# A change to a kernel

A Trainium2 kernel in Tile. Each change is traced through the code before it is run; then its result is given, and at the end why.

## The inputs

From the reference program:

~~~python
kernel_name = 'mk_macaron_d1_jaxref_r8_1e36f4'
~~~

The reference program's inputs, by name, type and shape:

~~~text
L0_attn_x: float32 [8, 512, 128]
L0_attn_Q: float32 [16, 64, 128]
L0_attn_K: float32 [16, 64, 128]
L0_attn_VO: float32 [16, 128, 128]
L0_ffn_qweights: int32 [6, 128, 128]
L0_ffn_scales: float32 [6, 128, 8]
L0_ffn_biases: float32 [6, 128]
L0_ffn_lora_a: float32 [6, 32, 128]
L0_ffn_lora_b: float32 [6, 128, 32]
L0_ffn_ln_gamma: float32 [3, 128]
L0_ffn_ln_beta: float32 [3, 128]
~~~

## The kernel

This version passes the check below.

~~~python
import math
from contextlib import ExitStack
import concourse.bass as bass
import concourse.tile as tile
from concourse import mybir
from concourse.bass import ts
from concourse.masks import make_identity
from concourse._compat import with_exitstack
F32 = mybir.dt.float32
I32 = mybir.dt.int32
AF = mybir.ActivationFunctionType
ALU = mybir.AluOpType
AX = mybir.AxisListType
@with_exitstack
def kernel_body(
    ctx: ExitStack,
    tc: tile.TileContext,
    x: bass.AP,
    wq: bass.AP,
    wk: bass.AP,
    vo: bass.AP,
    qweights: bass.AP,
    scales: bass.AP,
    biases: bass.AP,
    lora_a: bass.AP,
    lora_b: bass.AP,
    ln_gamma: bass.AP,
    ln_beta: bass.AP,
    out: bass.AP,
):
    nc = tc.nc
    B, T, D = x.shape
    H, R, _ = wq.shape
    NL = qweights.shape[0]
    NB = NL // 2
    NG = scales.shape[2]
    GROUP = D // NG
    LR = lora_a.shape[1]
    P = 128
    NC = T // P
    Q4 = P // 32
    EPS = 1e-5
    HP = H // 2
    SUP = 32.0
    assert 2 * R == P and H % 2 == 0
    assert D == P and T == NC * P == 512
    const = ctx.enter_context(tc.tile_pool(name="const", bufs=1))
    work = ctx.enter_context(tc.tile_pool(name="work", bufs=3))
    small = ctx.enter_context(tc.tile_pool(name="small", bufs=8))
    psum = ctx.enter_context(tc.tile_pool(name="psum", bufs=1, space=bass.MemoryType.PSUM))
    def bank(name, tag):
        return psum.tile([P, NC, P], F32, tag=tag, name=name, bufs=1)
    ident = const.tile([P, P], F32, name="ident")
    make_identity(nc, ident)
    mhalf = const.tile([P, NC], F32, name="mhalf")
    nc.gpsimd.memset(mhalf, -0.5)
    vecs = const.tile([P, D], F32, name="vecs")
    nc.gpsimd.memset(vecs, 0.0)
    dummy = const.tile([P, 4], F32, name="dummy")
    nc.gpsimd.memset(dummy, 0.0)
    xs = [const.tile([P, NC, D], F32, name=f"x{b}") for b in range(B)]
    def load_x(b):
        nc.sync.dma_start(out=xs[b], in_=x[b].rearrange("(p c) d -> p c d", c=NC))
    q_i = const.tile([P, NL, D], I32, name="q_i")
    qk_sb = work.tile([P, 2, HP, D], F32, tag="eT", name="qk_sb", bufs=3)
    q_sb, k_sb = qk_sb[:, 0, :, :], qk_sb[:, 1, :, :]
    sc = const.tile([P, NL, NG], F32, name="sc")
    la = const.tile([LR, NL, D], F32, name="la")
    lb = const.tile([P, NL, LR], F32, name="lb")
    bias_bc = const.tile([P, NB, D], F32, name="bias_bc")
    vo_sb = const.tile([P, H, D], F32, name="vo_sb")
    groups = [(0, 2), (2, NL)]
    def load_q(l0, l1):
        nc.scalar.dma_start(
            out=q_i[:, l0:l1, :], in_=qweights.rearrange("l o d -> o l d")[:, l0:l1, :]
        )
    load_x(0)
    nc.scalar.dma_start(out=sc, in_=scales.rearrange("l o g -> o l g"))
    load_q(*groups[0])
    nc.sync.dma_start(out=lb, in_=lora_b.rearrange("l o r -> o l r"))
    nc.sync.dma_start(out=la, in_=lora_a.rearrange("l r d -> r l d"))
    load_q(*groups[1])
    nc.sync.dma_start(out=vecs[0:NL, :], in_=biases)
    nc.sync.dma_start(out=vecs[NL : NL + NB, :], in_=ln_gamma)
    nc.sync.dma_start(out=vecs[NL + NB : NL + 2 * NB, :], in_=ln_beta)
    nc.sync.dma_start(out=q_sb, in_=wq.rearrange("(g two) r d -> (two r) g d", two=2))
    nc.sync.dma_start(out=k_sb, in_=wk.rearrange("(g two) r d -> (two r) g d", two=2))
    nc.scalar.dma_start(
        out=bias_bc,
        in_=biases.rearrange("(k two) d -> two k d", two=2)[0].partition_broadcast(P),
    )
    load_x(1)
    load_x(2)
    nc.sync.dma_start(out=vo_sb, in_=vo.rearrange("h d e -> d h e"))
    for b in range(3, B):
        load_x(b)
    tasks = []
    def at(t, fn, *args):
        tasks.append((t, len(tasks), fn, args))
    def run_tasks():
        for _, _, fn, args in sorted(tasks, key=lambda x: x[:2]):
            fn(*args)
        tasks.clear()
    block = nc.cur_bb.bb.instructions
    begin = len(block)
    def table(fn):
        nc.scalar.activation(dummy[:, 0:1], dummy[:, 1:2], fn)
    warm = {}
    def busy(n):
        for _ in range(n):
            nc.tensor.transpose(warm["p"], ident, ident)
    def idle_bank(tag):
        if tag == "scores":
            p = psum.tile([P, 2, T], F32, tag=tag, name=f"warm_{tag}", bufs=2)
            warm["p"] = p[:, 0, :P]
        else:
            warm["p"] = bank(f"warm_{tag}", tag)[:, 0, :]
    cols = const.tile([P, NL + 2 * NB], F32, name="cols")
    ncol = NL + 2 * NB
    beta_at = NL + NB
    def columns():
        pt = bank("pt_cols", "g1")
        nc.tensor.transpose(pt[:, 0, :ncol], vecs[:ncol, :], ident[:ncol, :ncol])
        nc.scalar.copy(cols, pt[:, 0, :ncol])
    w = const.tile([P, NL, NG, GROUP], F32, name="w")
    wf = w.rearrange("p l g k -> p l (g k)")
    lbT = const.tile([LR, NL, P], F32, name="lbT")
    wT = const.tile([P, NL, P], F32, name="wT")
    class Weights:
        def __init__(self, l0, l1):
            self.l0, self.l1, self.n = l0, l1, l1 - l0
        def dequantized(self):
            l = slice(self.l0, self.l1)
            nc.vector.tensor_scalar(wf[:, l, :], q_i[:, l, :], 1.0 / 7.5, -1.0, ALU.mult, ALU.add)
            nc.vector.tensor_tensor(
                w[:, l], w[:, l],
                sc[:, l, :].unsqueeze(3).to_broadcast([P, self.n, NG, GROUP]), ALU.mult,
            )
        def lora_turn(self):
            self.pt = pt = bank(f"pt_lb{self.l0}", "acc1")
            for l in range(self.n):
                nc.tensor.transpose(pt[:LR, l, :], lb[:, self.l0 + l, :], ident)
        def lora_keep(self):
            nc.vector.tensor_copy(lbT[:, self.l0 : self.l1, :], self.pt[:LR, : self.n, :])
        def lora(self):
            self.pl = bank(f"pl{self.l0}", "acc1")
            for l in range(self.n):
                nc.tensor.matmul(
                    self.pl[:, l, :], lhsT=lbT[:, self.l0 + l, :], rhs=la[:, self.l0 + l, :],
                    start=True, stop=True,
                )
        def add(self):
            l = slice(self.l0, self.l1)
            nc.vector.tensor_tensor(wf[:, l, :], wf[:, l, :], self.pl[:, : self.n, :], ALU.add)
        def turn(self):
            pt = bank(f"pt_w{self.l0}", "acc1")
            for l in range(self.n):
                nc.tensor.transpose(pt[:, l, :], wf[:, self.l0 + l, :], ident)
            nc.scalar.copy(wT[:, self.l0 : self.l1, :], pt[:, : self.n, :])
    qT_w = const.tile([P, HP, P], F32, name="qT_w")
    kT_w = const.tile([P, HP, P], F32, name="kT_w")
    def projection_weights(src, dst, g0, scale, nm, t, t_keep):
        def turn():
            pt = bank(f"pt_{nm}{g0}", "acc1")
            for j in range(NC):
                nc.tensor.transpose(pt[:, j, :], src[:, g0 + j, :], ident)
            at_keep.append(pt)
        at_keep = []
        at(t, turn)
        at(t_keep, lambda: nc.scalar.mul(dst[:, g0 : g0 + NC, :], at_keep[0], scale))
    def transposed(src, name, tag):
        n = src.shape[1]
        p = bank(name, tag)
        for c in range(n):
            nc.tensor.transpose(p[:, c, :], src[:, c, :], ident)
        return p[:, :n, :]
    class Norm:
        def __init__(self, src, name, tag):
            self.src, self.name, self.tag = src, name, tag
        def stats(self):
            n = self.n = self.src.shape[1]
            st = small.tile([P, NC, 6], F32, tag="st", name=f"st_{self.name}")
            self.mv = small.tile([P, NC, 2], F32, tag="mv", name=f"mv_{self.name}")
            for c in range(n):
                nc.vector.bn_stats(out=st[:, c, :], in_=self.src[:, c, :])
            for c in range(n):
                nc.vector.bn_aggr(out=self.mv[:, c, :], in_=st[:, c, :])
        def root(self):
            n = self.n
            self.rstd = rstd = small.tile([P, NC], F32, tag="rstd", name=f"rstd_{self.name}")
            nc.gpsimd.tensor_scalar(rstd[:, :n], self.mv[:, :n, 1], EPS, None, ALU.add)
            nc.gpsimd.tensor_tensor(rstd[:, :n], rstd[:, :n], mhalf[:, :n], ALU.pow)
        def scale(self):
            z = work.tile([P, NC, D], F32, tag="z", name=f"z_{self.name}")
            for c in range(self.n):
                nc.vector.tensor_scalar(
                    z[:, c, :], self.src[:, c, :], self.mv[:, c, 0:1],
                    self.rstd[:, c : c + 1],
                    ALU.subtract, ALU.mult,
                )
            self.z = z[:, : self.n, :]
        def turn(self):
            self.p = transposed(self.z, f"p_{self.name}", self.tag)
    hTs = {}
    class Block:
        def __init__(self, f, k, b, tag):
            self.k, self.b, self.tag, self.name = k, b, tag, f"{f}_{k}_{b}"
        def first(self):
            self.py = bank(f"py{self.name}", self.tag)
            for c in range(NC):
                nc.tensor.matmul(
                    self.py[:, c, :], lhsT=hTs[self.b][:, c, :], rhs=wT[:, 2 * self.k, :],
                    start=True, stop=True,
                )
        def biased(self):
            y = work.tile([P, NC, D], F32, tag="y", name=f"y{self.name}")
            nc.vector.tensor_tensor(
                y, self.py, bias_bc[:, self.k, :].unsqueeze(1).to_broadcast([P, NC, D]), ALU.add
            )
            self.norm = Norm(y, self.name, self.tag)
            self.norm.stats()
        def root(self):
            self.norm.root()
        def scale(self):
            self.norm.scale()
        def turn(self):
            self.norm.turn()
        def gelu(self):
            k = self.k
            self.aT = work.tile([P, NC, P], F32, tag="aT", name=f"aT{self.name}")
            nc.scalar.activation(
                self.aT, self.norm.p, AF.Gelu,
                bias=cols[:, beta_at + k : beta_at + k + 1],
                scale=cols[:, NL + k : NL + k + 1],
            )
        def second(self):
            self.po = bank(f"po{self.name}", self.tag)
            nc.tensor.matmul(
                self.po, lhsT=wT[:, 2 * self.k + 1, :], rhs=self.aT, start=True, stop=True
            )
        def add(self):
            i = 2 * self.k + 1
            nc.vector.scalar_tensor_tensor(
                hTs[self.b], self.po, cols[:, i : i + 1], hTs[self.b], ALU.add, ALU.add
            )
    def ffn_start(n, f, b):
        hTs[b] = work.tile([P, NC, P], F32, tag="hT", name=f"hT{f}_{b}", bufs=4)
        nc.scalar.copy(hTs[b], n.p)
    def ffn_add(f, b, tag):
        ph = transposed(hTs[b], f"ph{f}_{b}", tag)
        nc.vector.scalar_tensor_tensor(xs[b], ph, 0.5, xs[b], ALU.mult, ALU.add)
        if f == 1:
            store(b)
    class Part:
        def __init__(self, f, b, c0, c1, tag):
            self.b, self.c = b, slice(c0, c1)
            self.n, self.tag, self.name = c1 - c0, tag, f"{f}_{b}_{c0}"
        def norm(self, src, kind):
            self.nm = Norm(src, f"{kind}{self.name}", self.tag)
            self.nm.stats()
        def root(self):
            self.nm.root()
        def scale(self):
            self.nm.scale()
        def turn(self):
            self.nm.turn()
        def start(self):
            h = work.tile([P, NC, P], F32, tag="hT", name=f"hT{self.name}", bufs=4)
            self.hT = h[:, : self.n, :]
            nc.scalar.copy(self.hT, self.nm.p)
        def bias(self, k):
            h = psum.tile([P, 2, T], F32, tag="scores", name=f"py{k}_{self.name}", bufs=2)
            self.py = h[:, 0, : self.n * D].rearrange("p (c d) -> p c d", c=self.n)
            nc.tensor.matmul(
                self.py, lhsT=ident[:, 2 * k : 2 * k + 1].to_broadcast([P, P]),
                rhs=vecs.unsqueeze(1).to_broadcast([P, self.n, D]),
                start=True, stop=False,
            )
        def first(self, k):
            for c in range(self.n):
                nc.tensor.matmul(
                    self.py[:, c, :], lhsT=self.hT[:, c, :], rhs=wT[:, 2 * k, :],
                    start=False, stop=c == self.n - 1,
                )
        def block_norm(self, k):
            self.norm(self.py, f"b{k}_")
        def gelu(self, k):
            a = work.tile([P, NC, P], F32, tag="aT", name=f"aT{k}_{self.name}")
            self.aT = a[:, : self.n, :]
            nc.scalar.activation(
                self.aT, self.nm.p, AF.Gelu,
                bias=cols[:, beta_at + k : beta_at + k + 1],
                scale=cols[:, NL + k : NL + k + 1],
            )
        def second(self, k):
            self.po = bank(f"po{k}_{self.name}", self.tag)[:, : self.n, :]
            nc.tensor.matmul(
                self.po, lhsT=wT[:, 2 * k + 1, :], rhs=self.aT, start=True, stop=True
            )
        def add(self, k):
            i = 2 * k + 1
            nc.vector.scalar_tensor_tensor(
                self.hT, self.po, cols[:, i : i + 1], self.hT, ALU.add, ALU.add
            )
        def end(self):
            self.ph = transposed(self.hT, f"ph{self.name}", self.tag)
        def sum(self):
            x = xs[self.b][:, self.c, :]
            nc.vector.scalar_tensor_tensor(x, self.ph, 0.5, x, ALU.mult, ALU.add)
    def lay_parts(f, b, times, t_block, lag, idle, then):
        HB, LAG = 5.5, 2.55
        for i in range(2):
            m = Part(f, b, 2 * i, 2 * i + 2, f"g{i}")
            for t, fn in zip(times[i], (
                lambda m=m: (m.norm(xs[b][:, m.c, :], "n"), m.root()), m.scale, m.turn, m.start,
                lambda m=m: m.bias(0),
            )):
                at(t, fn)
            for k in range(NB):
                t = t_block + HB * k + (0, lag if k == 0 else LAG)[i]
                at(t, m.first, k)
                at(t + 0.6, m.block_norm, k)
                at(t + 1.3, m.root)
                at(t + 2.5, m.scale)
                at(t + 3.0, m.turn)
                at(t + 3.6, m.gelu, k)
                at(t + 4.25, m.second, k)
                if k + 1 < NB:
                    at(t + 4.3, m.bias, k + 1)
                at(t + 5.0, m.add, k)
                if i == 0:
                    for dt, n in ((0.6, 3), (2.0, 2), (3.4, idle[k]), (4.9, 2)):
                        at(t + dt, busy, n)
            t = t_block + HB * NB + LAG * i
            at(t, m.end)
            at(t + 0.4, m.sum)
            then(m, t)
    def exp_again():
        table(AF.Exp)
    TURNS = B * HP // 2
    class Unit:
        def __init__(self, f, b):
            self.f, self.b, self.tag = f, b, f"g{f}"
            self.n = Norm(xs[b], f"n{f}_{b}", self.tag)
        def lay_start(self, times, tag=None):
            if tag:
                self.tag = self.n.tag = tag
            for at_n, (fn, *args) in zip(times, (
                (self.n.stats,), (self.n.root,), (self.n.scale,), (self.n.turn,),
                (ffn_start, self.n, self.f, self.b),
            )):
                at(at_n, fn, *args)
        def lay_blocks(self, s, i, other={}):
            for k in range(NB):
                m = Block(self.f, k, self.b, self.tag)
                for x, fn in zip(other.get(("first", k)) or T_FIRST[s % 4][i], (
                    m.first, m.biased, m.root, m.scale
                )):
                    at(s * SUP + x, fn)
                s += 1
                for x, fn in zip(other.get(("second", k)) or (
                    17.65 + 0.1 * i, 22.0 + 0.1 * i, 26.0, 25.4 + 0.8 * i, 26.3 + 0.8 * i
                ), (m.turn, m.gelu, exp_again, m.second, m.add)):
                    if x:
                        at(s * SUP + x, fn)
            at(
                s * SUP + other.get("end", 31.5 if s % 4 == 0 else 28.8),
                ffn_add, self.f, self.b, self.tag,
            )
    xTs, accs = {}, {}
    def lay_attn_input(b, t):
        n = Norm(xs[b], f"an{b}", "g0")
        def keep():
            xTs[b] = work.tile([P, NC, P], F32, tag="xT", name=f"axT{b}", bufs=2)
            nc.scalar.copy(xTs[b], n.p)
        at(t - SUP + 29.3, n.stats)
        at(t + 0.2, n.root)
        at(t + 4.7, n.scale)
        at(t + 17.65, n.turn)
        at(t + 17.8, keep)
    T_SCORES = (0.2, 1.05, 5.35, 6.2, 10.5, 11.35, 15.65, 16.5)
    T_MAX = (1.15, 2.3, 6.3, 7.45, 11.45, 12.6, 16.6, 17.75)
    T_EXP = (2.4, 3.8, 7.6, 9.0, 12.7, 14.1, 17.9, 19.3)
    T_INV = (3.9, 5.3, 8.65, 10.3, 14.15, 15.4, 20.1, 20.6)
    T_POOL = (4.0, 5.4, 9.2, 10.4, 14.2, 15.5, 20.15, 20.65)
    T_ACT = (5.3, 5.9, 10.4, 11.0, 15.5, 16.1, 20.7, 21.3)
    T_TURN = (8.7, 10.4, 14.2, 15.5, 18.9, 20.5, 21.9, 23.2)
    T_EARLY, T_LATE = (28.9, 29.7, 32.3, 35.6), (31.4, 32.0, 33.8, 36.0)
    T_FIRST = (
        (T_EARLY, None), (T_EARLY, (24.2, 25.0, 26.8, 35.5)), (None, T_EARLY),
        ((25.5, 26.5, 28.5, 35.5), T_EARLY), (T_EARLY, T_LATE),
    )
    class Pair:
        def __init__(self, n):
            self.n, self.b, self.g = n, n // HP, n % HP
            self.name = f"{self.b}_{self.g}"
            self.last = n == B * HP - 1
        def qk_tile(self):
            self.qk = work.tile([P, 2, T], F32, tag="qk", name=f"qk{self.name}", bufs=2)
        def project(self, i, tag):
            if i == 0:
                self.qk_tile()
            self.pg = bank(f"p{'qk'[i]}{self.name}", tag)
            nc.tensor.matmul(
                self.pg, lhsT=(qT_w, kT_w)[i][:, self.g, :], rhs=xTs[self.b],
                start=True, stop=True,
            )
            pg = self.pg
            return lambda: nc.scalar.copy(self.qk[:, i, :], pg.rearrange("p c q -> p (c q)"))
        def lay_project(self, i, tag, t, t_keep):
            done = []
            at(t, lambda: done.append(self.project(i, tag)))
            at(t_keep, lambda: done[0]())
        def project_both(self):
            self.qk_tile()
            self.pg = psum.tile([P, 2, T], F32, tag="scores", name=f"pqk{self.name}", bufs=2)
            for i in range(2):
                nc.tensor.matmul(
                    self.pg[:, i, :], lhsT=(qT_w, kT_w)[i][:, self.g, :], rhs=xTs[self.b],
                    start=True, stop=True,
                )
        def keep_both(self):
            nc.scalar.copy(self.qk, self.pg)
        def project_part(self, j, i, tag):
            pg = bank(f"p{'qk'[j]}{self.name}_{i}", tag)[:, :2, :]
            nc.tensor.matmul(
                pg, lhsT=(qT_w, kT_w)[j][:, self.g, :], rhs=xTs[self.b][:, 2 * i : 2 * i + 2, :],
                start=True, stop=True,
            )
            nc.scalar.copy(self.qk[:, j, ts(i, T // 2)], pg.rearrange("p c q -> p (c q)"))
        def v_tile(self):
            self.v = work.tile([P, NC, 2, D], F32, tag="v", name=f"v{self.name}", bufs=3)
        def value(self, p, c):
            nc.tensor.matmul(
                p, lhsT=xTs[self.b][:, c, :], rhs=vo_sb[:, 2 * self.g : 2 * self.g + 2, :],
                start=True, stop=True,
            )
        def values(self):
            self.v_tile()
            self.pv = psum.tile([P, NC, 2, D], F32, tag="scores", name=f"pv{self.name}", bufs=2)
            for c in range(NC):
                self.value(self.pv[:, c, :, :], c)
        def keep_values(self):
            for c in (0, NC // 2):
                nc.scalar.copy(self.v[:, c : c + NC // 2], self.pv[:, c : c + NC // 2])
        def lay_half_values(self, i, tag, t, t_keep):
            p = []
            def products():
                if i == 0:
                    self.v_tile()
                p.append(bank(f"pv{self.name}_{i}", tag))
                for c in range(2):
                    self.value(p[0][:, 2 * c : 2 * c + 2, :], 2 * i + c)
            at(t, products)
            at(t_keep, lambda: nc.scalar.copy(
                self.v[:, 2 * i : 2 * i + 2, :, :].rearrange("p c h d -> p (c h) d"), p[0]
            ))
        def scores(self, c):
            if c == 0:
                self.nm = small.tile([P, NC, 2], F32, tag="nm", name=f"nm{self.name}")
                self.den = small.tile([P, NC, 2], F32, tag="den", name=f"den{self.name}")
                self.rden = small.tile([P, NC, 2], F32, tag="rden", name=f"rden{self.name}")
                self.ps, self.e = {}, {}
            ps = psum.tile([P, 2, T], F32, tag="scores", name=f"ps{self.name}_{c}", bufs=2)
            for j in range(2):
                rows = slice(j * R, (j + 1) * R)
                nc.tensor.matmul(
                    ps[:, j, :], lhsT=self.qk[rows, 0, ts(c, P)], rhs=self.qk[rows, 1, :],
                    start=True, stop=True,
                )
            self.ps[c] = ps
        def maxima(self, c):
            nc.vector.tensor_reduce(self.nm[:, c, :], self.ps[c], AX.X, ALU.max, negate=True)
        def exps(self, c):
            e = work.tile([P, 2, T], F32, tag="e", name=f"e{self.name}_{c}", bufs=4)
            for j in range(2):
                nc.scalar.activation(
                    e[:, j, :], self.ps[c][:, j, :], AF.Exp,
                    bias=self.nm[:, c, j : j + 1], accum_out=self.den[:, c, j : j + 1],
                )
            self.e[c] = e
        def inverse(self, c):
            nc.vector.reciprocal(self.rden[:, c, :], self.den[:, c, :])
        def divide(self, c, j, engine):
            e, r = self.e[c][:, j, :], self.rden[:, c, j : j + 1]
            if engine == "pool":
                nc.gpsimd.tensor_scalar(e, e, r, None, ALU.mult)
            else:
                nc.scalar.activation(e, e, AF.Copy, scale=r)
        def turn(self, c):
            if c == 0:
                self.tr = work.tile(
                    [P, Q4, 2 * NC, NC, 32], F32, tag="tr", name=f"tr{self.name}", bufs=2
                )
            nc.vector.transpose(
                self.tr[:, :, :, c, :],
                self.e[c].rearrange("p h (k j r) -> p j (h k) r", j=Q4, r=32),
            )
        def exchange(self):
            self.eT = work.tile(
                [P, Q4, 2 * NC, P], F32, tag="eT", name=f"eT{self.name}", bufs=3
            )
            for s in range(Q4):
                for i in range(Q4):
                    j = (i + s) % Q4
                    queue = nc.scalar if self.last and i % 2 else nc.sync
                    queue.dma_start(
                        out=self.eT[32 * j : 32 * (j + 1), i, :, :].rearrange("p a q -> p (a q)"),
                        in_=self.tr[32 * i : 32 * (i + 1), j, :, :, :].rearrange(
                            "p a c r -> p (a c r)"
                        ),
                    )
        def attend(self, j, k, tiles):
            first = self.g == 0 and j == 0 and k == 0
            if first:
                accs[self.b] = [
                    psum.tile([P, T], F32, tag=f"acc{i}", name=f"acc{i}_{self.b}", bufs=1)
                    for i in range(2)
                ]
            end = self.g == HP - 1 and k == NC - 1
            for i in range(tiles):
                rows = slice(i * P // tiles, (i + 1) * P // tiles)
                nc.tensor.matmul(
                    accs[self.b][i], lhsT=self.v[rows, k, j, :],
                    rhs=self.eT[rows, :, j * NC + k, :], start=first,
                    stop=end and (j == 1 or i == 1)
                    or self.b == B - 1 and i == 1 and self.g == HP - 3 and j == 0 and k == NC - 1,
                )
    def by_chunks(p, n=NC):
        return p.rearrange("p (i c q) -> p i c q", i=Q4, q=32)
    def attn_copy(b, a):
        a.append(work.tile([P, T], F32, tag="a", name=f"a{b}", bufs=1))
        nc.scalar.copy(a[0], accs[b][1])
    def attn_add(b, a):
        oT = work.tile([P, NC, P], F32, tag="oT", name=f"oT{b}", bufs=2)
        nc.vector.tensor_tensor(
            oT.rearrange("p c (i q) -> p i c q", q=32), by_chunks(accs[b][0]), by_chunks(a[0]),
            ALU.add,
        )
        def turn():
            po = transposed(oT, f"pot{b}", "acc1")
            nc.vector.tensor_tensor(xs[b], xs[b], po, ALU.add)
        return turn
    def lay_last_sum(b, t, times):
        for i in range(2):
            c = slice(2 * i, 2 * i + 2)
            oT = work.tile([P, NC, P], F32, tag="oT", name=f"oT{b}_{i}", bufs=2)[:, :2, :]
            p = []
            at(t, lambda i=i, c=c, oT=oT: (nc.scalar.copy if i else nc.vector.tensor_copy)(
                oT.rearrange("p c (i q) -> p i c q", q=32), by_chunks(accs[b][0])[:, :, c, :],
            ))
            at(t + times[i][0], lambda i=i, oT=oT, p=p: p.append(
                transposed(oT, f"pot{b}_{i}", f"g{i}")
            ))
            at(t + times[i][1], lambda c=c, p=p: nc.vector.tensor_tensor(
                xs[b][:, c, :], xs[b][:, c, :], p[0], ALU.add
            ))
    def lay_other_sum(b, t):
        a = work.tile([P, NC, P], F32, tag="oT", name=f"other{b}", bufs=2)
        at(t, lambda: nc.scalar.copy(
            a.rearrange("p c (i q) -> p i c q", q=32), by_chunks(accs[b][1])
        ))
        def add():
            p = transposed(a, f"pother{b}", "g0")
            nc.vector.tensor_tensor(xs[b], xs[b], p, ALU.add)
        at(t + 3.9, add)
    pairs = [Pair(n) for n in range(B * HP)]
    def lay_turn(s):
        t = s * SUP
        two = pairs[2 * s : 2 * s + 2]
        last = s == TURNS - 1
        for x in range(2 * NC):
            m, c = two[x // NC], x % NC
            early = last and x > NC + 1
            at(t + T_SCORES[x], m.scores, c)
            at(t + T_MAX[x], m.maxima, c)
            at(t + (T_EXP[x] if not early else 17.9 + 1.4 * (c - 2)), m.exps, c)
            at(t + (T_INV[x] if not early else 20.1 + 1.2 * (c - 2)), m.inverse, c)
            at(t + (T_POOL[x] if not early else 20.2 + 1.2 * (c - 2)), m.divide, c, 0, "pool")
            at(t + (T_ACT[x] if not early else 20.3 + 1.25 * (c - 2)), m.divide, c, 1, "act")
            u = 21.5 + 1.3 * (c - 2) if early else T_TURN[x]
            if last and x in (2, 3):
                u = 11.4 + 1.15 * (x - 2)
            at(t + u, m.turn, c)
        at(t + (16.4 if not last else 12.58), two[0].exchange)
        at(t + (24.5 if not last else 22.9), two[1].exchange)
        if not last:
            a, b = pairs[2 * s + 2], pairs[2 * s + 3]
            for m, u, d in ((a, 21.9, 23.6), (b, 27.0, 28.7)) if s else (
                (a, 19.0, 20.68), (b, 21.9, 22.5)
            ):
                at(t + u, m.project_both)
                at(t + d, m.keep_both)
        if s:
            at(t + (23.6 if not last else 19.6), two[0].values)
            at(t + (25.3 if not last else 20.4), two[0].keep_values)
        u, d = (20.2, 22.0) if last else (29.7, 31.4) if s else (23.6, 25.3)
        at(t + u, two[1].values)
        at(t + d, two[1].keep_values)
        if s:
            a, b = pairs[2 * s - 2], pairs[2 * s - 1]
            for m, j, u in ((a, 0, 1.9), (a, 1, 7.1), (b, 0, 12.2)):
                for k in range(NC):
                    at(t + u + 0.43 * k, m.attend, j, k, 2)
            for k in range(NC):
                u = 31.8 if k == NC - 1 and s % 4 in (1, 3) and not last else 18.5 + 0.43 * k
                at(t + u, b.attend, 1, k, 1)
        if s and s % (HP // 2) == 0:
            r = s // (HP // 2) - 1
            done, a = [], []
            at(t + 17.85, attn_copy, r, a)
            at(t + 24.4, lambda: done.append(attn_add(r, a)))
            at(t + 28.75, lambda: done[0]())
    def store(b):
        nc.sync.dma_start(out=out[b].rearrange("(p c) d -> p c d", c=NC), in_=xs[b])
    T0 = -33.0
    at(T0 + 0.1, table, AF.Gelu)
    at(T0 + 1.4, idle_bank, "acc0")
    at(T0 + 1.5, busy, 18)
    at(T0 + 6.0, busy, 4)
    at(T0 + 9.65, columns)
    for (l0, l1), times in zip(groups, (
        (5.4, 5.5, 6.1, 6.55, 7.3, 7.8), (8.3, 9.0, 10.0, 11.4, 12.5, 12.65)
    )):
        m = Weights(l0, l1)
        for t, fn in zip(
            times, (m.dequantized, m.lora_turn, m.lora_keep, m.lora, m.add, m.turn)
        ):
            at(T0 + t, fn)
    for (t, t_keep), (src, dst, g0, scale, nm) in zip((
        (17.55, 18.0), (20.0, 20.4), (23.05, 23.4), (26.0, 26.1)
    ), (
        (q_sb, qT_w, 0, 1.0 / math.sqrt(D), "q"), (k_sb, kT_w, 0, 1.0, "k"),
        (q_sb, qT_w, NC, 1.0 / math.sqrt(D), "q"), (k_sb, kT_w, NC, 1.0, "k"),
    )):
        projection_weights(src, dst, g0, scale, nm, T0 + t, T0 + t_keep)
    def input_part(m, t):
        def keep():
            if m.c.start == 0:
                xTs[m.b] = work.tile([P, NC, P], F32, tag="xT", name=f"axT{m.b}", bufs=2)
            nc.scalar.copy(xTs[m.b][:, m.c, :], m.nm.p)
        at(t + 0.8, m.norm, xs[m.b][:, m.c, :], "an")
        at(t + 1.6, m.root)
        at(t + 2.9, m.scale)
        at(t + 3.6, m.turn)
        at(t + 4.1, keep)
    lay_parts(
        0, 0, [[T0 + t for t in times] for times in (
            (3.7, 6.4, 7.2, 7.6, 7.5), (4.3, 7.7, 8.2, 8.6, 9.6)
        )],
        T0 + 8.7, 2.55, (2, 2, 2), input_part,
    )
    at(T0 + 27.3, table, AF.Exp)
    for t in (26.6, 28.0, 29.9, 30.8):
        at(T0 + t, busy, 6)
    for t in (5.3, 10.4, 15.6, 16.4 + 15.5):
        at(t, busy, 8)
    pairs[0].qk_tile()
    for i in range(2):
        for j, tm, tag in zip((1, 0), ((-3.6, -3.5), (-1.1, 0.1))[i], ("acc1", f"g{i}")):
            at(tm, pairs[0].project_part, j, i, tag)
    pairs[1].lay_project(0, "g1", 2.4, 3.72)
    pairs[1].lay_project(1, "acc1", 3.2, 3.74)
    pairs[0].lay_half_values(0, "acc1", 9.5, 10.3)
    pairs[0].lay_half_values(1, "acc1", 13.0, 15.4)
    for s in range(TURNS):
        lay_turn(s)
    m = Unit(0, 1)
    m.lay_start((-3.3, -2.9, -1.6, 1.95, 3.7), "g0")
    m.lay_blocks(-1, 0, {
        ("first", 0): (36.5, 36.9, 38.4, 40.6), ("second", 0): (10.2, 11.5, 11.6, 13.9, 14.1),
        ("first", 1): (17.66, 20.7, 21.7, 35.6), ("first", 2): T_FIRST[1][0],
    })
    m = Unit(0, 2)
    m.lay_start((-1.5, -1.4, 3.5, 7.1, 8.9), "g1")
    m.lay_blocks(0, 1, {
        ("first", 0): (9.45, 26.0, 27.5, 36.2), ("first", 1): T_LATE, ("first", 2): T_LATE,
    })
    Q = HP // 2
    for b in range(B):
        if b:
            lay_attn_input(b, (b * Q - 1) * SUP)
        if b > 2:
            s = (b - 1) * Q - 1
            t = s * SUP
            m = Unit(0, b)
            m.lay_start((t - 5.0, t + 1.1, t + 16.58, t + 20.3, t + 20.7))
            m.lay_blocks(s, 0)
        if b < B - 1:
            s = (b + 1) * Q + 1
            t = s * SUP
            m = Unit(1, b)
            m.lay_start((t + 0.1, t + 1.1, t + 4.7, t + 17.65, t + 17.85))
            m.lay_blocks(s, 1, {
                ("second", 1): (17.75, 21.8, None, 43.2, 43.3),
                ("first", 2): (44.4, 44.5, 45.0, 45.4),
                ("second", 2): (13.5, 13.6, None, 27.7, 27.8),
                "end": 28.9,
            } if b == B - 2 else {})
    t = TURNS * SUP
    a, b = pairs[-2:]
    for i in range(2 * NC):
        at(t + 10.0 + 0.43 * i, a.attend, i // NC, i % NC, 1)
        at(t + 26.0 + 0.43 * i, b.attend, i // NC, i % NC, 1)
    lay_other_sum(B - 1, t - SUP + 21.6)
    E = t + 30.0
    def store_part(m, t):
        at(t + 0.8, lambda: nc.sync.dma_start(
            out=out[m.b].rearrange("(p c) d -> p c d", c=NC)[:, m.c, :], in_=xs[m.b][:, m.c, :]
        ))
    at(t + 25.8, idle_bank, "scores")
    at(t + 25.9, busy, 12)
    lay_last_sum(B - 1, E, ((0.9, 1.4), (1.0, 2.4)))
    lay_parts(
        1, B - 1, [[E + t for t in times] for times in (
            (1.8, 3.7, 4.2, 4.6, 1.5), (2.8, 4.8, 5.3, 5.7, 1.6)
        )],
        E + 5.0, 1.4, (6, 6, 6), store_part,
    )
    at(E + 1.65, idle_bank, "acc1")
    at(E + 1.7, busy, 18)
    run_tasks()
    end = len(block)
    before = {}
    for i in list(block)[begin:end]:
        if i.engine in before:
            tc.add_manual_dep(
                i, before[i.engine],
                mybir.DependencyInfo(mybir.DependencyClass.NoSync, mybir.DependencyReason.DATA),
                reason="order of the tasks",
            )
        before[i.engine] = i.name
_INS = [
    "L0_attn_x",
    "L0_attn_Q",
    "L0_attn_K",
    "L0_attn_VO",
    "L0_ffn_qweights",
    "L0_ffn_scales",
    "L0_ffn_biases",
    "L0_ffn_lora_a",
    "L0_ffn_lora_b",
    "L0_ffn_ln_gamma",
    "L0_ffn_ln_beta",
]
def kernel(**inputs):
    import numpy as _np
    import concourse.bacc as _bacc
    import concourse.tile as _tile
    from concourse import mybir as _mybir
    from concourse.bass_utils import run_bass_kernel_spmd as _run
    nc = _bacc.Bacc("TRN2", target_bir_lowering=False, num_devices=1)
    arrays, args = {}, []
    for name in _INS:
        a = _np.ascontiguousarray(inputs[name])
        arrays[f"in_{name}_dram"] = a
        args.append(
            nc.dram_tensor(
                f"in_{name}_dram", a.shape, _mybir.dt.from_np(a.dtype), kind="ExternalInput"
            ).ap()
        )
    shape = inputs["L0_attn_x"].shape
    args.append(nc.dram_tensor("out_0_dram", shape, F32, kind="ExternalOutput").ap())
    with _tile.TileContext(nc) as tc:
        kernel_body(tc, *args)
    r = _run(nc, [arrays], core_ids=[0])
    return r.results[0]["out_0_dram"]
~~~

## The check

Each version is built for the chip and then run in the instruction-level simulator with its race detector on. The run must end, and the outputs must be finite and agree with the reference within bounds. A version can fail by a data race, a semaphore race, a deadlock, NaN or inf, wrong values, a read of memory that it has not written, or a refusal by the build. The simulator fills memory that was never written with NaN and refuses most reads of bytes that still belong to an earlier tile. Tile gives a tile its slot at its first write; tiles of one tag take their slots in the order in which the code first writes them, while other ready work may be reordered; a deadlock over slots is found when the kernel is built.

## Change 1, to the kernel above

~~~diff
--- before.py
+++ after.py
@@ -172,7 +172,9 @@
         n = src.shape[1]
         p = bank(name, tag)
         for c in range(n):
-            nc.tensor.transpose(p[:, c, :], src[:, c, :], ident)
+            for h in range(2):
+                r = slice(64*h,64*h+64)
+                nc.tensor.transpose(p[:, c, 64*h:64*h+64], src[r, c, :], ident[r, r])
         return p[:, :n, :]
     class Norm:
         def __init__(self, src, name, tag):
~~~

### Trace

1. The diff has one hunk, inside `transposed(src, name, tag)`. The single transpose of chunk `c` becomes two, for h = 0 and 1, with `r = slice(64*h, 64*h+64)`. Source becomes `src[r, c, :]`, identity becomes `ident[r, r]`, destination becomes `p[:, c, 64*h:64*h+64]`. It touches PSUM tags g0, g1 and acc1 through `bank(name, tag)`. No pool, tag, tile shape or DMA changes.

2. Shapes and values. `src` is [128, n, 128]. For h = 0 the input is partitions 0..63 by 128 columns, and the identity is `ident[0:64, 0:64]`. A transpose is `in.T @ identity`, so K = 64, M = 128, N = 64, and the output is [128, 64] in columns 0..63. For h = 1 the input is partitions 64..127, the identity is `ident[64:128, 64:128]`, which is the 64x64 unit block on the diagonal, and the output goes to columns 64..127. Element (d, q) of the chunk receives src[q, d], as before. The values are right if both writes land.

3. Operand legality. Both operands of the h = 1 transpose start at partition 64, so they agree on the row position; outputs start at partition 0 and are fp32 like the input. `columns` already has the form of a partial K with `ident[:ncol, :ncol]`. No shape refusal follows. `ident` is written by `make_identity` over its full [P, P], so the block at 64:128 is initialized.

4. Coverage. Trip c = 0 writes columns 0..63 then 64..127 of chunk 0; for n = 4 the middle trip c = 2 does the same in chunk 2, and c = 3 ends at column 511. For n = 2, as in `Part`, chunks 0 and 1 are filled and `p[:, :n, :]` returns just those. Nothing is read unwritten.

5. Accumulation bits. Could a later transpose's clearing spoil an earlier one? Clearing concerns bits, not data, and each address is written once without accumulation. Readers take the data alone, so finite values are unaffected by this path.

6. Banks. `bank` allocates `psum.tile([P, NC, P], F32, ...)`: 4 x 128 x 4 = 2048 bytes per partition, exactly one 2 KiB bank. So every transpose of one call writes the same bank, and with M = 128 all four quadrants of it.

7. Which part of the array does each use? Question: are the h = 0 and h = 1 instructions on different row tiles? The contraction for h = 0 lies on partitions 0..63 (row position 0), for h = 1 on 64..127 (row position 64). The Trainium skill's tensor-engine page says the row position follows from where the SBUF operands start, and that matmuls on distinct row groups run concurrently, starting about 4 ns apart. With N = 64 streaming takes longer than that, so the two writes overlap in time.

8. Is anything between them? They are adjacent TensorE instructions in one loop. `before[i.engine]` adds only `NoSync` edges, which fix issue order, and no other engine's instruction must intervene. Issue order does not separate two row tiles. The Trainium skill's PSUM page states that different row tiles may not access one bank at the same time, that software must synchronize them, and that such writes into one bank and quadrant raise a collision or give wrong sums.

9. Does the surrounding kernel split rows the same way into one bank? In `scores`, `rows` 0..63 and 64..127 go to `ps[:, j, :]`, where each j spans 512 fp32, a separate bank. In `attend` with `tiles` = 2, half i goes to `accs[self.b][i]`, tags acc0 and acc1, again separate banks. These row-split matmuls keep apart what the changed loop puts together.

10. First trip that meets it. `lay_parts(0, 0, ...)` runs `m.turn` at T0 + 7.2 with tag g0: `transposed(self.z, ...)` issues (c=0,h=0), (c=0,h=1), (c=1,h=0), (c=1,h=1). Each consecutive pair alternates row position 0 and 64 into the g0 bank. The same occurs later in `Part.end`, `ffn_add`, `attn_add` and both last sums.

11. Other classes. Readers such as `nc.scalar.copy(self.hT, self.nm.p)` depend on the tile and still wait for its writers. No wait was removed and no slot order changed, so no deadlock or semaphore fault arises. More TensorE instructions cost only time.

12. Weighing. Arithmetic, shapes and coverage hold. The remaining fault is certain in structure: unordered concurrent TensorE writes from two row tiles into one PSUM bank, at the first norm of batch 0. A detector that covers bank conflicts should report it before any values are compared. The forecast is a data race of the PSUM bank kind; the residual doubt is whether the detector models row tiles for transposes.

Verdict before the run: it fails with a data race (chance of passing: 13 in 100).

### Result

The version failed with a data race.

~~~text
PsumBankConflict: PSUM bank conflict (core 0): PE WRITE(p_n0_0_0_177) and the earlier PE WRITE(p_n0_0_0_177) both use PSUM bank 2, partitions 0-31, and nothing orders them: the earlier instruction is PE instruction #27 and engine PE is only synchronized with PE instructions through #20. PSUM collision: two Tensor Engine matmuls from different row tiles (stationary operands at SBUF partitions 0 and 64, tiling mode 64x128) write the same PSUM bank quadrant (partitions 0-127 and 0-127) without ordering. The PE array runs different row tiles of one tiling mode concurrently; on trn2 this is NRT error 1004 (PSUM_COLLISION) at 4 or more fp32 columns per matmul and silently wrong sums at 1-2 columns.
Prior Instruction I-178 :  PE Matmult wait:S[DVE_49]>=12 out=[dt.float32@p_n0_0_0_177_set:[[512, 128], [1, 64]]] in=[dt.float32@ident_67_set:[[128, 64], [1, 64]], dt.float32@z_n0_0_0_171_set:[[512, 64], [1, 128]]] start_tensor_calc=True stop_tensor_calc=True is_transpose=True tile_size=(64, 128) tile_position=(0, 0) 
Current Instruction I-179 :  PE Matmult out=[dt.float32@p_n0_0_0_177_set+64:[[512, 128], [1, 64]]] in=[dt.float32@ident_67_set+8256:[[128, 64], [1, 64]], dt.float32@z_n0_0_0_171_set+32768:[[512, 64], [1, 128]]] start_tensor_calc=True stop_tensor_calc=True is_transpose=True tile_size=(64, 128) tile_position=(64, 0) 
~~~

## Trying a fix

Steps 7, 8 and 10 found it: PE instructions I-178 and I-179, stationary operands at partitions 0 and 64, write bank 2 (p_n0_0_0_177) unordered. All eight banks are taken, so both halves need one row tile: split the source's columns, hence output partitions, instead of its rows.

~~~diff
--- before.py
+++ after.py
@@ -175,5 +175,5 @@
             for h in range(2):
                 r = slice(64*h,64*h+64)
-                nc.tensor.transpose(p[:, c, 64*h:64*h+64], src[r, c, :], ident[r, r])
+                nc.tensor.transpose(p[r, c, :], src[:, c, r], ident)
         return p[:, :n, :]
     class Norm:
~~~

Each half now contracts over all 128 partitions, so both share the row position 0 and differ only in column tile, writing partitions 0-63 and 64-127. Different column tiles may share a bank on disjoint partitions. Output row d still receives column d of the chunk, and both halves fill it. No bank or tile is added. The new risk is whether an fp32 transpose whose output starts at partition 64 is accepted; `lora_turn` shows only narrow outputs at partition 0. Chance of passing: 88 in 100.

The patched version was refused by the build.

~~~text
DOES NOT COMPILE: (Matmult: I-179)Source Kernel "kernel:"File "kernel.py",line 177 [INTERNAL_ERROR] [NCC_IBIR151] PSUM partition on transpose matrix multiplication outputs must be 0, got partition 64 instead!
[cut]
~~~

### A second try, on top of the first

The collision is gone from the message, but the first patch fell short: the build refuses it before any run, so whether the bank conflict is cured was not yet shown. NCC_IBIR151 names I-179, line 177: a transpose's PSUM output must start at partition 0, got 64. That is h = 1 writing `p[r, c, :]` with r = 64..127, which the first patch introduced. A repair has to start every output at partition 0, as the change did, and every operand there too, so that both halves use one row tile. Then the halves must be output columns: `src[:, c, :]` against `ident[:, r]`, 128 by 64. A transpose with a non-square identity is shown nowhere in the kernel; an ordinary matmul computes the same lhsT.T @ rhs, and `Block.first` already writes chunks of one bank with start and stop set.

~~~diff
--- before.py
+++ after.py
@@ -175,5 +175,7 @@
             for h in range(2):
                 r = slice(64*h,64*h+64)
-                nc.tensor.transpose(p[r, c, :], src[:, c, r], ident)
+                nc.tensor.matmul(
+                    p[:, c, r], lhsT=src[:, c, :], rhs=ident[:, r], start=True, stop=True,
+                )
         return p[:, :n, :]
     class Norm:
~~~

Both products contract over partitions 0-127 and write from partition 0, so they share one full tile and queue order suffices in the bank. Half h gives element (d, q) the sum over p of src[p, d] times ident[p, q], which is src[q, d], for its 64 columns. The second start clears bits, not data, and nothing accumulates. The new risk is rounding, since a matmul replaces the transpose mode; multiplying by ones and zeros should stay within bounds. Chance of passing: 93 in 100.

The patched version passed the check.

The pass confirms that two 64-column halves on one row tile need no further order, and that the values stay within bounds; the patched version was not run on a chip. The patch cures the fault. It gives up the 64-row contraction and the transpose mode. "A repair has to start every output at partition 0" is too strong: the refusal speaks of "transpose matrix multiplication outputs", not of ordinary matmuls. Both tries also go too far in holding that the halves need one row tile: two row tiles may write one bank where a wait orders the second write after the first.

## Why change 1 failed

The deciding rule stands on the Trainium skill's PSUM page and in the failing run: different row tiles may not write one bank at the same time, and software must order them. Before the change, a full 128-row transpose kept every chunk on one row tile.

On a chip the change would be expected to fail too: each write has 64 fp32 columns, and error 1004 is measured from 4 columns upward.

The first patch met a second rule, stated by the build: a transpose's PSUM output must start at partition 0.

The trace in hindsight. Steps 6 to 8 decided it, and the run bore out the call named in step 10. Step 9's contrast holds: `scores` and two-tile `attend` send their row halves to separate banks. The residual doubt of step 12 is settled: the detector models row tiles for transposes as well. The patched version shows that the halves could stay, once both contracted over partitions 0-127, with an ordinary matmul against `ident[:, r]`.

To carry over. When TensorE transposes or matmuls use different row tiles of one tiling mode, check that they write different PSUM banks or quadrants, or are ordered; disjoint columns of one bank and quadrant and issue order do not suffice.
